# A change to a kernel

A Trainium2 kernel in raw Bass. Each change is traced through the code before it is run; then its result is given, and at the end why.

## The inputs

From the reference program:

~~~python
kernel_name = 'mk_gnn_preln_d4_gnn_r8_1a58f6'
~~~

The reference program's inputs, by name, type and shape:

~~~text
x: float32 [1250, 512]
src: int32 [40000]
dst: int32 [40000]
edge_attr_20: float32 [40000, 20]
edge_attr_4: float32 [40000, 4]
edge_type_32: int32 [40000]
edge_weight: float32 [40000]
edge_weight1: float32 [40000, 1]
L0_gnn_bases: float32 [8, 512, 512]
L0_gnn_w_comp: float32 [32, 8]
L0_gnn_h_bias: float32 [512]
L1_gnn_W1: float32 [512, 512]
L1_gnn_b1: float32 [512]
L1_gnn_W2: float32 [512, 512]
L1_gnn_b2: float32 [512]
L2_gnn_w_in2f_s: float32 [128, 32]
L2_gnn_w_in2f_v: float32 [128, 32]
L2_gnn_W1: float32 [20, 32]
L2_gnn_b1: float32 [32]
L2_gnn_W2: float32 [32, 192]
L2_gnn_b2: float32 [192]
L2_gnn_w_f2o1_s: float32 [64, 128]
L2_gnn_w_f2o1_v: float32 [64, 128]
L2_gnn_w_f2o2_s: float32 [128, 128]
L2_gnn_w_f2o2_v: float32 [128, 128]
L3_gnn_label: int32 [1]
L3_gnn_W1_l: float32 [512, 512]
L3_gnn_W1_r: float32 [512, 512]
L3_gnn_b1: float32 [512]
L3_gnn_W2_l: float32 [512, 512]
L3_gnn_W2_r: float32 [512, 512]
L3_gnn_b2: float32 [512]
~~~

## The kernel

This version passes the check below. Parts that the changes do not touch are left out, as marked.

~~~python
import concourse.bass as bass
from concourse import mybir
from contextlib import ExitStack
P = 128
NODES, FEAT, EDGES = 1250, 512, 40000
BLOCKS = -(-NODES // P)
LAST = NODES - (BLOCKS - 1) * P
KIN = FEAT // P
CHUNKS = 320
REAL_CHUNKS = -(-EDGES // P)
TAIL = EDGES - (REAL_CHUNKS - 1) * P
BASES, RELS = 8, 32
WIN = 16
WINDOWS = -(-NODES // WIN)
DSTP = WINDOWS * WIN
AWIN = WIN * BLOCKS
RING = 8
QUAD = 4
# ... lines 19 to 29 stand in the diff
EPS = 1e-5
COLS = [(0, 417), (417, 834), (834, 1250)]
ETS = 8
SLICES = CHUNKS // QUAD // ETS
assert EDGES // GROUP + BLOCKS <= GROUPS
# ... lines 35 to 39 left out
    def up(self):
        self.n = self.n + 1
        return 1
def graph_layers(nc, src, dst, etype, norm, attr, x, bases, w_comp, h_bias, g_w1, g_b1, g_w2, g_b2,
# ... lines 44 to 53 left out
    with ctx:
        def sb(scope, name, shape, dt):
            return scope.enter_context(nc.sbuf_tensor(name, shape, dt))
        def sem(name):
            return ctx.enter_context(nc.semaphore(name))
        ident = sb(ctx, "ident", [P, P], f32)
        ones = sb(ctx, "ones", [P, P], f32)
        below = sb(ctx, "below", [P, P], bf16)
        ones_b = sb(ctx, "ones_b", [P, P], bf16)
# ... lines 63 to 127 left out
        late = ExitStack()
        adj = sb(late, "adj", [P, BLOCKS, NODES], f32)
        xs = sb(late, "xs", [P, BLOCKS, FEAT], f32)
        hs = sb(late, "hs", [P, BLOCKS, FEAT], f32)
        gt = sb(late, "gt", [P, KIN, NODES], f32)
        ht = sb(late, "ht", [P, KIN, NODES], f32)
        wa = sb(late, "wa", [P, KIN, FEAT], f32)
        wb = sb(late, "wb", [P, KIN, FEAT], f32)
        b_a = sb(late, "b_a", [P, FEAT], f32)
        b_b = sb(late, "b_b", [P, FEAT], f32)
        low = sb(late, "low", [P, 2, FEAT], f32)
        deg = sb(late, "deg", [P, BLOCKS], f32)
        dis = sb(late, "dis", [P, BLOCKS], f32)
        inv = sb(late, "inv", [P, BLOCKS], f32)
        seg_i = sb(late, "seg_i", [1, GROUPS], i32)
        seg_f = sb(late, "seg_f", [1, GROUPS], f32)
# ... lines 144 to 170 stand in the diff
        def semaphores(names):
            return [sem(n) for n in names.split()]
        ld_tab, ld_wc, ld_bias, st_h, st_zero, ld_w12, ld_w2b, st_out, st_u, ld_mp, ld_mq, ld_x1 = semaphores(
            "ld_tab ld_wc ld_bias st_h st_zero ld_w12 ld_w2b st_out st_u ld_mp ld_mq ld_x1")
        ld_x = semaphores("ld_x0 ld_x1a ld_x2")
        ld_et = semaphores("ld_et0 ld_et1")
        ld_base = semaphores("ld_base0 ld_base1 ld_base2 ld_base3")
        ld_xt, st_xt = semaphores("ld_xt0 ld_xt1"), semaphores("st_xt0 st_xt1")
        ld_att, st_att = semaphores("ld_att0 ld_att1"), semaphores("st_att0 st_att1")
        ld_at = semaphores("ld_at0 ld_at1")
        st_o = semaphores("st_o0 st_o1")
        gathered = [sem(f"gathered{i}") for i in range(RING)]
        u_in = [sem(f"u_in{i}") for i in range(QUAD)]
        const, cnt_in, hit_ok, g_o, ga_o, z_zero, z_zero_a, et_hot, win_out, win_pe, cnt_pe, coef_pe, coef_ok, fit_ok = semaphores(
            "const cnt_in hit_ok g_o ga_o z_zero z_zero_a et_hot win_out win_pe cnt_pe coef_pe coef_ok fit_ok")
        ln_stat, ln_std, ln_rs, ln_h = semaphores("ln_stat ln_std ln_rs ln_h")
        idx_ok, spread_ok, z_pe, z_add = semaphores("idx_ok spread_ok z_pe z_add")
        g_idx, g_gath, g_spread, g_pe, g_add, edges_done = semaphores(
            "g_idx g_gath g_spread g_pe g_add edges_done")
        in_ok, rank_pe, rank_ok, cnt_zero = semaphores("in_ok rank_pe rank_ok cnt_zero")
        hot_ok, a_pe, a_add, ga_hot, ga_pe, ga_add, cnt_done = semaphores(
            "hot_ok a_pe a_add ga_hot ga_pe ga_add cnt_done")
        tile_pe, half_pe, o_free, o_done, att_ok = semaphores(
# ... lines 194 to 201 stand in the diff
        REAL_QUADS = -(-REAL_CHUNKS // QUAD)
        ATT_DONE = [16 * len([t for t in range(REAL_CHUNKS) if t // QUAD % 2 == par]) for par in range(2)]
        def steps(eng, n, first, last, body, skip=0):
            for i in range(skip, first):
                body(i)
            with eng.Fori(first, n - last) as i:
                body(i)
            for i in range(n - last, n):
                body(i)
# ... lines 211 to 223 stand in the diff
            return value if isinstance(value, int) else eng.to_reg(value)
        def after(eng, s, value):
            if not isinstance(value, int) or value > 0:
                eng.wait_ge(s, value)
        block = ctx.enter_context(nc.Block())
        @block.sync
        def _(sp):
# ... lines 231 to 255 left out
            def attributes(g, par, lap):
                after(sp, st_att[par], 16 * QUAD * lap)
# ... lines 258 to 265 left out
                sp.wait_ge(st_att[par], ATT_DONE[par])
            sp.wait_ge(cnt_zero, 2)
            for c in range(QUAD):
                h = slice(HID * c, HID * (c + 1))
# ... lines 270 to 289 stand in the diff
            sp.dma_start(qv_t, m_qv).then_inc(ld_mq, 16)
            sp.wait_ge(lin_ok, 2 * BLOCKS)
            for t, w in ((wa, s_w1l), (wb, s_w1r)):
                sp.dma_start(t[:, :, :], w.rearrange("(k p) f -> p k f", p=P)).then_inc(ld_w3, 16)
            for t, w in ((b_a, s_b1), (b_b, s_b2)):
                sp.dma_start(t[:, :], w.to_broadcast([P, FEAT])).then_inc(ld_w3, 16)
# ... lines 296 to 298 left out
            steps(sp, STEPS // QUAD // 2, 1, 0, sorted_pair, skip=1)
            sorted_quad(STEPS // QUAD - 1, 0)
# ... lines 301 to 309 left out
        def _(act):
            def ln_std_of(k, n):
                r = rows(n)
                act.wait_ge(ln_stat, BLOCKS * k + n + 1)
                nc.scalar.activation(std[0:r, n:n + 1], mv[0:r, n, 1:2], ACT.Sqrt, bias=epsb[0:r, :]).then_inc(ln_std, 1)
            def ln_h_of(k, n, src_t, dst_t):
                r = rows(n)
                act.wait_ge(ln_rs, BLOCKS * k + n + 1)
                nc.scalar.activation(dst_t[0:r, n, :], src_t[0:r, n, :], ACT.Relu, bias=nmr[0:r, n:n + 1],
                                     scale=rstd[0:r, n:n + 1]).then_inc(ln_h, 1)
# ... lines 320 to 328 left out
            nc.scalar.activation(zk[2], zk[0], ACT.Copy).then_inc(z_zero_a, 1)
            act.wait_ge(st_h, 16 * BLOCKS)
            nc.scalar.activation(zk[3], zk[0], ACT.Copy).then_inc(z_zero_a, 1)
            act.wait_ge(edges_done, 1)
            act.dma_start(bias0[:, :], h_bias.to_broadcast([P, FEAT])).then_inc(ld_bias, 16)
# ... lines 334 to 358 left out
            for t, w in ((b_a, g_b1), (b_b, g_b2)):
                act.dma_start(t[:, :], w.to_broadcast([P, FEAT])).then_inc(ld_w12, 16)
            act.wait_ge(half_pe, 2)
            act.wait_ge(cnt_done, 1)
            for s in range(5, BLOCKS):
                nc.scalar.activation(adj[:, s, :], cnt[:, s, 0:NODES], ACT.Copy).then_inc(adj_act, 1)
# ... lines 365 to 368 left out
            def evacuate_transposed(r, n):
                act.wait_ge(agg_pe, n_agg.n + 1)
                bank = ps[n_agg.n % 4]
# ... lines 372 to 375 left out
            def evacuate_aggregated():
                for a, b in COLS:
                    for k in range(KIN):
                        act.wait_ge(agg_pe, n_agg.n + 1)
                        bank = ps[n_agg.n % 4]
                        n_agg.up()
                        nc.scalar.activation(gt[:, k, a:b], bank[:, 0:b - a], ACT.Copy).then_inc(gt_ok, n_gt.up())
# ... lines 383 to 391 left out
            for n in range(BLOCKS + 1):
                if n < BLOCKS:
                    evacuate_transposed(rows(n), n)
                if n:
                    r = rows(n - 1)
                    act.wait_ge(u_pe, n)
                    nc.scalar.activation(u[0:r, (n - 1) // 4, (n - 1) % 4, :], ps[4 + (n - 1) % 2][0:r, 0:P], ACT.Copy,
                                         scale=scale_b).then_inc(u_ev, 1)
# ... lines 400 to 431 stand in the diff
                    m = n + 2
# ... lines 433 to 441 stand in the diff
                    r = rows(m)
                    bank = ps[2 + m % 2]
                    act.wait_ge(q_o, m + 1)
                    after(act, q_pe, m - 1)
                    nc.scalar.activation(ssp[:, m % 2, 0, 0:r], bank[:, 0:r], ACT.Abs, scale=scale_f).then_inc(act_o, 1)
# ... lines 447 to 457 stand in the diff
                for n in range(BLOCKS):
                    evacuate_transposed(rows(n), n)
                evacuate_aggregated()
                if lay == 0:
# ... lines 462 to 466 left out
        def _(pool):
# ... lines 468 to 486 left out
            def gather_ring(i, par, skip):
                for c in range(RING):
# ... lines 489 to 492 left out
                    used = in_reg(pool, i * 2 * RING + par * RING + c - RING + 1)
                    pool.wait_ge(fit_ok, 1)
                    if not skip:
                        pool.wait_ge(z_pe, used)
# ... lines 497 to 507 left out
            with pool.Else():
                with pool.Fori(0, REAL_CHUNKS) as c:
                    used = in_reg(pool, c * WINDOWS + 1)
                    pool.wait_ge(fit_ok, 1)
                    pool.wait_ge(g_add, used)
# ... lines 513 to 523 left out
            def scatter_quad(g, par, lap, tail):
                at_i = att[:, par, :, :].bitcast(i32)
                loaded, copied = in_reg(pool, lap * 16 + 16), in_reg(pool, g + 1)
                pool.wait_ge(rank_ok, 1)
                pool.wait_ge(ld_att[par], loaded)
# ... lines 529 to 548 left out
                           allow_small_or_imprecise_dtypes=True)
            nc.gpsimd.memset(w1_blk[:, :], 0.0)
            nc.gpsimd.memset(w2_blk[:, :], 0.0).then_inc(cnt_zero, 1)
            pool.wait_ge(st_u, 16 * BLOCKS)
# ... lines 553 to 561 stand in the diff
                    nc.gpsimd.indirect_dma_start(
                        out=u[:, s8 % QUAD, c, :], out_offset=None, in_=u_rows,
                        in_offset=bass.IndirectOffsetOnAxis(ap=at_i[:, c, DSTC:DSTC + 1], axis=0))\
                        .then_inc(u_in[s8 % QUAD], 16)
            for st in range(8):
                gather_dst(st, st % 2, st % 8)
            with pool.Fori(1, STEPS // 8) as i:
                for s8 in range(8):
                    gather_dst(i * 8 + s8, s8 % 2, s8)
            for st in range(STEPS // 8 * 8, STEPS):
                gather_dst(st, st % 2, st % 8)
        @block.tensor
        def _(pe):
            mm = nc.tensor.matmul
            pe.wait_ge(const, 2)
            pe.wait_ge(win_out, 1)
            mm(ps[5][:, 0:CHUNKS], ones[0:1, :], win_f[0:1, :], start=True, stop=True).then_inc(win_pe, 1)
            pe.wait_ge(cnt_in, 1)
            mm(ps[6][0:1, 0:1], inside[:, 0:1], ones[:, 0:1], start=True, stop=True).then_inc(cnt_pe, 1)
            pe.wait_ge(ld_wc, 16 * QUAD)
            for j in range(CHUNKS // QUAD // ETS):
# ... lines 583 to 585 left out
                for g in range(ETS):
                    last = mm(ps[j % 5][:, g * QUAD * BASES:(g + 1) * QUAD * BASES], et_1[:, j % 2, g * P:(g + 1) * P],
                              wc_blk[:, :], start=True, stop=True)
                last.then_inc(coef_pe, 1)
# ... lines 590 to 592 left out
            def add_edges(bank, h_slot, s_of):
                for k in range(KIN):
                    last = mm(bank[:, k * P:(k + 1) * P], gath[:, h_slot, k * P:(k + 1) * P],
# ... lines 596 to 616 left out
            for k in range(BLOCKS):
                pe.wait_ge(in_ok, k + 1)
                mm(ps[5][:, 0:CHUNKS], below[:, :], in_blk, start=True, stop=True)
                mm(ps[6][:, 0:CHUNKS], ones_b[:, :], in_blk, start=True, stop=True).then_inc(rank_pe, 1)
# ... lines 621 to 652 left out
            for n in range(BLOCKS):
                r = rows(n)
                for s in range(BLOCKS):
                    last = mm(ps[7][0:r, n:n + 1], adj[0:rows(s), s, n * P:n * P + r], ones[0:rows(s), 0:1],
                              start=(s == 0), stop=(s == BLOCKS - 1))
            last.then_inc(deg_pe, 1)
            n_agg, n_lin = Count(), Count()
            ready = Count()
            def transpose_block(n):
                r = rows(n)
                after(pe, gt_ok, n_agg.n - 3)
                bank = ps[n_agg.n % 4]
                n_agg.up()
                for k in range(KIN):
                    last = nc.tensor.transpose(bank[:, k * P:k * P + r], hs[0:r, n, k * P:(k + 1) * P], ident[0:r, 0:r])
                last.then_inc(agg_pe, 1)
            def aggregate(h_sem, h_base):
                for j, (a, b) in enumerate(COLS):
                    for k in range(KIN):
                        after(pe, gt_ok, n_agg.n - 3)
                        bank = ps[n_agg.n % 4]
                        n_agg.up()
                        for s in range(BLOCKS):
                            if j == 0 and k == 0:
                                pe.wait_ge(h_sem, h_base + s + 1)
                            last = mm(bank[:, 0:b - a], hs[0:rows(s), s, k * P:(k + 1) * P], adj[0:rows(s), s, a:b],
                                      start=(s == 0), stop=(s == BLOCKS - 1))
                        last.then_inc(agg_pe, 1)
            def product(n, t, w):
                r = rows(n)
                after(pe, lin_ok, n_lin.n - 3)
                bank = ps[4 + n_lin.n % 4]
                n_lin.up()
                for k in range(KIN):
                    last = mm(bank[0:r, :], t[:, k, n * P:n * P + r], w[:, k, :], start=(k == 0), stop=(k == KIN - 1))
                last.then_inc(lin_pe, 1)
# ... lines 689 to 698 left out
            pe.wait_ge(ld_mp, 16 * 15)
            for n in range(BLOCKS + 1):
                if n < BLOCKS:
# ... lines 702 to 704 left out
                    bank = ps[n_agg.n % 4]
                    n_agg.up()
                    nc.tensor.transpose(bank[:, 0:r], hs[0:r, n, 0:P], ident[0:r, 0:r])
                    for c in range(3):
                        last = nc.tensor.transpose(bank[:, (c + 1) * P:(c + 1) * P + r], hs[0:r, n, P + c:FEAT:3],
                                                   ident[0:r, 0:r])
                    last.then_inc(agg_pe, 1)
                if n:
# ... lines 713 to 715 left out
                        pe.wait_ge(lin_ok, 2 * BLOCKS)
                    after(pe, u_ev, m - 1)
                    for j in range(4):
                        last = mm(ps[4 + m % 2][0:r, j * HID:(j + 1) * HID], ht[:, j, m * P:m * P + r],
# ... lines 720 to 746 stand in the diff
                        after(pe, m_add, 2 * st + g - 3)
                        for c in range(2):
                            last = mm(ps[4 + 2 * par + g][:, 0:MSG], hot[:, par, 2 * g + c, :], msg[:, par, 2 * g + c, :],
# ... lines 750 to 756 stand in the diff
                if n + 2 < BLOCKS:
# ... lines 758 to 766 stand in the diff
                    r = rows(m)
# ... lines 768 to 778 stand in the diff
                    r = rows(n)
                    bank = ps[4 + n % 2]
                    pe.wait_ge(q_ok, n + 1)
                    after(pe, q_x, n)
                    mm(bank[0:r, 0:P], sv_t[:, n % 2, 0, 0:r], qs_t, start=True, stop=True)
                    for c in range(3):
                        last = mm(bank[0:r, (c + 1) * P:(c + 2) * P], sv_t[:, n % 2, c + 1, 0:r], qv_t,
                                  start=True, stop=True)
                    last.then_inc(q_pe, 1)
            for lay in range(2):
                for n in range(BLOCKS):
                    if lay == 0:
                        pe.wait_ge(ln_h, 3 * BLOCKS + n + 1)
                        if n == 0:
                            pe.wait_ge(q_act, BLOCKS)
                            pe.wait_ge(q_x, BLOCKS + 1)
# ... lines 795 to 805 left out
        def _(dve):
            v = nc.vector
            n_v = Count()
            def layernorm(k, src_t, ready, scaled=False):
                at_stat, at_std = {}, {}
                for i in range(BLOCKS + 3):
# ... lines 812 to 828 left out
                    if i >= 3:
                        n, r = i - 3, rows(i - 3)
                        dve.wait_ge(dve_o, at_std[n])
                        v.tensor_scalar(nmr[0:r, n:n + 1], mv[0:r, n, 0:1], rstd[0:r, n:n + 1], -1.0,
                                        ALU.mult, ALU.mult).then_inc(ln_rs, 1)
# ... lines 834 to 1041 left out
            for n in range(BLOCKS):
# ... lines 1043 to 1046 left out
                last = v.tensor_tensor(diag, diag, ident[0:r, 0:r], ALU.add)
            last.then_inc(adj_ok, 1)
            v.memset(seg_g[:, :], float(GROUP)).then_inc(dve_o, n_v.up())
            dve.wait_ge(dve_o, n_v.n)
            v.tensor_tensor_scan(seg_f[:, :], ones[0:1, 0:1].to_broadcast([1, GROUPS]), seg_g[:, :], -float(GROUP),
                                 ALU.mult, ALU.add).then_inc(dve_o, n_v.up())
# ... lines 1053 to 1059 left out
            v.tensor_scalar(seg_i[:, :], seg_g[:, :], float(MSG), None, ALU.mult).then_inc(dve_o, n_v.up())
# ... lines 1061 to 1064 left out
            v.tensor_scalar(inv[:, :], deg[:, :], -1.0, 1.0, ALU.add, ALU.max).then_inc(dve_o, n_v.up())
# ... lines 1066 to 1072 left out
            def add_bias(k):
                for n in range(BLOCKS):
                    r = rows(n)
                    dve.wait_ge(ln_h, BLOCKS * k + n + 1)
                    v.tensor_tensor(xs[0:r, n, :], xs[0:r, n, :], b_b[0:r, :], ALU.add).then_inc(dve_o, n_v.up())
# ... lines 1078 to 1083 left out
            for n in range(BLOCKS):
                r = rows(n)
                bank = lin_bank(n)
                if n >= 2:
                    dve.wait_ge(act_h, n - 1)
                v.scalar_tensor_tensor(low[0:r, n % 2, :], bank[0:r, :], dis[0:r, n:n + 1], b_a[0:r, :], ALU.mult, ALU.add)\
                    .then_inc(lin_ok, 1)
            for n in range(BLOCKS):
                r = rows(n)
                bank = lin_bank(BLOCKS + n)
                v.scalar_tensor_tensor(xs[0:r, n, :], bank[0:r, :], dis[0:r, n:n + 1], xs[0:r, n, :], ALU.mult, ALU.add)\
# ... lines 1095 to 1153 stand in the diff
                    else:
                        seg_at[0] = load4(seg_i[0:1, bass.ds(st * 2 - 2, QUAD)], MSG * (BLOCKS - 1))
                if not (isinstance(st, int) and st < 1):
                    add_groups(st - 1, 1 - par, seg_at[0][0:2] if par == 0 else seg_at[0][2:4])
            def add_groups(st, par, seg):
                for g in range(2):
                    dve.wait_ge(m_pe, 2 * st + g + 1)
                    dve.wait_ge(m_add, 2 * st + g)
                    a = agg[:, bass.ds(seg[g], MSG)]
# ... lines 1163 to 1172 stand in the diff
                    dve.wait_ge(q_act, m + 1)
                    after(dve, q_pe, m - 1)
                    v.scalar_tensor_tensor(sv_t[:, m % 2, 0, 0:r], ssp[:, m % 2, 0, 0:r], -LOG2, ssp[:, m % 2, 2, 0:r],
                                           ALU.add, ALU.add).then_inc(q_ok, 1)
                if n >= 0:
                    r = rows(n)
                    bank = ps[4 + n % 2]
                    dve.wait_ge(q_pe, n + 1)
                    v.scalar_tensor_tensor(xs[0:r, n, 0:P], bank[0:r, 0:P], P ** -0.5, xs[0:r, n, 0:P],
                                           ALU.mult, ALU.add)
                    xv = xs[0:r, n, P:FEAT].rearrange("p (d c) -> p c d", c=3)
                    v.scalar_tensor_tensor(xv, bank[0:r, P:FEAT].rearrange("p (c d) -> p c d", c=3), P ** -0.5, xv,
                                           ALU.mult, ALU.add).then_inc(q_x, 1)
            layernorm(3, xs, lambda n: dve.wait_ge(q_x, n + 2))
            dve.wait_ge(ld_w3, 64)
            add_bias(3)
            for lay in range(2):
                for n in range(BLOCKS):
                    r = rows(n)
                    unit = 2 * BLOCKS * (lay + 1) + 2 * n
                    bank = lin_bank(unit)
# ... lines 1194 to 1201 left out
                    bank = lin_bank(unit + 1)
                    dve.wait_ge(lin_ok, unit + 1)
                    v.tensor_tensor(low[0:r, n % 2, :], low[0:r, n % 2, :], bank[0:r, :], ALU.add).then_inc(lin_ok, 1)
def kernel(x, src, dst, edge_attr_20, edge_attr_4, edge_type_32, edge_weight, edge_weight1, L0_gnn_bases, L0_gnn_w_comp,
# ... lines 1206 to 1220 left out
    arrays = dict(
# ... lines 1222 to 1228 left out
        m_b2=np.asarray(L2_gnn_b2).reshape(HID, 6)[:, order].T.reshape(1, 4 * HID),
        m_os=L2_gnn_w_f2o1_s, m_ov=L2_gnn_w_f2o1_v, m_qs=L2_gnn_w_f2o2_s, m_qv=L2_gnn_w_f2o2_v,
# ... lines 1231 to 1242 left out
~~~

## The check

Each version is built for the chip and then run in the instruction-level simulator with its race detector on. The run must end, and the outputs must be finite and agree with the reference within bounds. A version can fail by a data race, a semaphore race, a deadlock, NaN or inf, wrong values, a read of memory that it has not written, or a refusal by the build. The simulator fills memory that was never written with NaN and refuses most reads of bytes that still belong to an earlier tile.

## Change 1, to the kernel above

~~~diff
--- before.py
+++ after.py
@@ -19,11 +19,12 @@
 GROUP = 2 * P
 STEPS = 84
 GROUPS = 2 * STEPS
+RADIALS = STEPS // QUAD
 SLOTS = GROUPS * GROUP
 ROW = 32
 YCOL, RCUT, DSTC, SRCC = 20, 24, 25, 26
 RAD, HID = 20, 32
-MSG = 320
+MSG = 256
 PADDST = 4096
 LOG2 = 0.6931471805599453
 IS3 = 3.0 ** -0.5
@@ -144,27 +145,31 @@
         seg_g = sb(late, "seg_g", [1, GROUPS], f32)
         at = sb(late, "at", [P, 2, QUAD, 2, 2 * ROW], f32)
         u = sb(late, "u", [P, QUAD, QUAD, P], f32)
-        ey = sb(late, "ey", [P, 2, QUAD, 3, 2 * HID], f32)
         py = sb(late, "py", [P, 2, QUAD, 2 * HID], f32)
+        vy = sb(late, "vy", [P, QUAD, 3, HID], f32)
+        v_sum = sb(late, "v_sum", [P, QUAD, HID], f32)
+        sw = sb(late, "sw", [P, QUAD, HID], f32)
         msg = sb(late, "msg", [P, 2, QUAD, MSG], f32)
         hot = sb(late, "hot", [P, 2, QUAD, P], f32)
-        yr = sb(late, "yr", [P, 4, QUAD, 4], f32)
-        at_t = sb(late, "at_t", [P, 2, P], f32)
-        soft = sb(late, "soft", [P, 2, 3, P], f32)
-        hid = sb(late, "hid", [P, 2, P], f32)
+        yr = sb(late, "yr", [P, 2, QUAD * QUAD, 4], f32)
+        src_of = sb(late, "src_of", [P, 2, QUAD * QUAD, 1], f32)
+        at_t = sb(late, "at_t", [P, QUAD * P], f32)
+        soft = sb(late, "soft", [P, 2, QUAD * P], f32)
+        hid = sb(late, "hid", [P, 2, QUAD * P], f32)
         iota_h = sb(late, "iota_h", [P, P], f32)
         w1_blk = sb(late, "w1_blk", [P, P], f32)
         w2_blk = sb(late, "w2_blk", [P, QUAD * P], f32)
         b1_c = sb(late, "b1_c", [P, 1], f32)
-        b2_f = sb(late, "b2_f", [1, 2, P], f32)
-        b2_r = sb(late, "b2_r", [1, 3, P], bf16)
+        b2_f = sb(late, "b2_f", [3, 2, P], f32)
+        b2_r = sb(late, "b2_r", [3, P], bf16)
+        b2_p = sb(late, "b2_p", [3, 3, P], bf16)
         ws_t = sb(late, "ws_t", [P, HID], f32)
         wv_t = sb(late, "wv_t", [P, HID], f32)
         late.close()
         agg = gt[:, :, :].rearrange("p k n -> p (k n)")[:, 0:BLOCKS * MSG]
         flat = ht[:, :, :].rearrange("p k n -> p (k n)")
         os_t, ov_t, qs_t, qv_t = (flat[:, P * i:P * (i + 1)] for i in range(4))
-        agg_t = flat[:, 4 * P:10 * P].rearrange("p (a j n) -> p a j n", a=2, j=3)
+        agg_t = flat[:, 4 * P:8 * P].rearrange("p (a j n) -> p a j n", a=2, j=2)
         sv_t = flat[:, 10 * P:18 * P].rearrange("p (a j n) -> p a j n", a=2, j=4)
         ssp = flat[:, 18 * P:24 * P].rearrange("p (a j n) -> p a j n", a=2, j=3)
         ps = [ctx.enter_context(nc.psum_tensor(f"ps{i}", [P, 512], f32)) for i in range(8)]
@@ -194,8 +199,8 @@
             "tile_pe half_pe o_free o_done att_ok")
         adj_act, adj_ok, deg_pe, deg_ok, deg_sq, agg_pe, gt_ok, lin_pe, lin_ok, act_h = semaphores(
             "adj_act adj_ok deg_pe deg_ok deg_sq agg_pe gt_ok lin_pe lin_ok act_h")
-        u_pe, u_ev, t_pe, t_act, h_pe, h_act, h_ok, w_pe, e_ok, y_ok, p_ok, m_ok, m_pe, m_add, pre_ok = semaphores(
-            "u_pe u_ev t_pe t_act h_pe h_act h_ok w_pe e_ok y_ok p_ok m_ok m_pe m_add pre_ok")
+        u_pe, u_ev, t_pe, t_act, h_pe, h_act, h_ok, w_pe, y_ok, p_ok, v_ok, m_ok, m_pe, m_add, pre_ok = semaphores(
+            "u_pe u_ev t_pe t_act h_pe h_act h_ok w_pe y_ok p_ok v_ok m_ok m_pe m_add pre_ok")
         q_t, q_ev, q_o, q_act, q_ok, q_pe, q_x = semaphores("q_t q_ev q_o q_act q_ok q_pe q_x")
         dve_o, act_o = semaphores("dve_o act_o")
         ld_w3, ld_w4 = semaphores("ld_w3 ld_w4")
@@ -211,13 +216,17 @@
         def valid(st):
             return not isinstance(st, int) or 0 <= st < STEPS
         def message_steps(eng, body):
-            for st in range(-3, 8):
-                body(st, st % 2, st % 8)
+            for st in range(-QUAD, 8):
+                body(st, st // QUAD, st % 2, st % 8)
             with eng.Fori(1, STEPS // 8) as i:
                 for s8 in range(8):
-                    body(i * 8 + s8, s8 % 2, s8)
+                    body(i * 8 + s8, i * 2 + s8 // QUAD, s8 % 2, s8)
             for st in range(STEPS // 8 * 8, STEPS):
-                body(st, st % 2, st % 8)
+                body(st, st // QUAD, st % 2, st % 8)
+        def more(r):
+            return not isinstance(r, int) or r < RADIALS
+        def loaded(r, rpar):
+            return (r - rpar) * 8 + 16
         def lap16(st, s):
             return 2 * (st - s) + 16 * (s // 8) + 16
         def in_reg(eng, value):
@@ -270,20 +279,21 @@
                 sp.dma_start(w1_blk[HID * c:HID * c + RAD, h], m_w1).then_inc(ld_mp, 16)
                 sp.dma_start(w2_blk[h, P * c:P * (c + 1)], m_w2).then_inc(ld_mp, 16)
                 sp.dma_start(b1_c[h, :], m_b1).then_inc(ld_mp, 16)
-            sp.dma_start(b2_f[0:1, 0, :], m_b2).then_inc(ld_mp, 16)
+            sp.dma_start(b2_f[:, 0, :], m_b2.to_broadcast([3, P])).then_inc(ld_mp, 16)
             sp.dma_start(ws_t[:, :], m_ws).then_inc(ld_mp, 16)
             sp.dma_start(wv_t[:, :], m_wv).then_inc(ld_mp, 16)
             def sorted_quad(qn, par):
-                after(sp, m_ok, QUAD * (qn - 1))
+                if not isinstance(qn, int) or qn >= 2:
+                    sp.wait_ge(u_in[QUAD - 1], 64 * (qn - 1))
+                    sp.wait_ge(t_pe, qn - 1)
+                    sp.wait_ge(y_ok, qn - 1)
                 sp.dma_start(at[:, par, :, :, :].rearrange("p s g w -> p (s g) w"),
                              slots[bass.ds(qn * QUAD * 2 * GROUP, QUAD * 2 * GROUP), :].rearrange(
                                  "(s p c) w -> p s (c w)", p=P, c=2)).then_inc(ld_at[par], 16)
             for qn in range(2):
                 sorted_quad(qn, qn)
             sp.wait_ge(u_ev, BLOCKS)
-            for i in range(QUAD):
-                a = min(i, 1)
-                sp.dma_start(os_t[HID * i:HID * (i + 1), :], m_os[HID * a:HID * (a + 1), :]).then_inc(ld_mq, 16)
+            sp.dma_start(os_t[0:2 * HID, :], m_os).then_inc(ld_mq, 16)
             for i in range(2):
                 sp.dma_start(ov_t[2 * HID * i:2 * HID * (i + 1), :], m_ov).then_inc(ld_mq, 16)
             sp.dma_start(qs_t, m_qs).then_inc(ld_mq, 16)
@@ -400,32 +410,34 @@
                     act.wait_ge(u_ev, n)
                     act.dma_start(u_rows[(n - 1) * P:(n - 1) * P + r, :], u[0:r, (n - 1) // 4, (n - 1) % 4, :])\
                         .then_inc(st_u, 16)
-            def radial(st, par, s8):
-                if valid(st + 3):
-                    act.wait_ge(t_pe, st + 4)
-                    after(act, h_pe, st + 2)
-                    nc.scalar.activation(at_t[:, 1 - par, :], ps[2][:, 0:P], ACT.Copy).then_inc(t_act, 1)
-                if valid(st + 2):
-                    act.wait_ge(h_pe, st + 3)
-                    after(act, h_ok, st + 1)
-                    nc.scalar.activation(soft[:, par, 0, :], ps[3][:, 0:P], ACT.Abs, bias=b1_c[:, :]).then_inc(act_o, 1)
-                    nc.scalar.activation(soft[:, par, 2, :], ps[3][:, 0:P], ACT.Relu, bias=b1_c[:, :]).then_inc(h_act, 1)
-                    act.wait_ge(act_o, 2 * (st + 2) + 1)
-                    nc.scalar.activation(soft[:, par, 1, :], soft[:, par, 0, :], ACT.Exp, scale=-1.0).then_inc(act_o, 1)
-                    act.wait_ge(act_o, 2 * (st + 2) + 2)
-                    nc.scalar.activation(soft[:, par, 0, :], soft[:, par, 1, :], ACT.Ln, bias=1.0).then_inc(h_act, 1)
+            def radial(st, r, par, s8):
                 if valid(st + 1):
+                    rn, rpar = (r + (s8 + 1) // QUAD - s8 // QUAD, (s8 + 1) // QUAD % 2)
                     act.wait_ge(w_pe, st + 2)
-                    act.wait_ge(y_ok, st + 2)
+                    act.wait_ge(y_ok, rn + 1)
                     after(act, m_ok, st)
                     for c in range(QUAD):
-                        for y in range(3):
-                            last = nc.scalar.activation(ey[:, 1 - par, c, y, :], ps[1 - par][:, c * P + 64:c * P + 128],
-                                                        ACT.Copy, scale=yr[:, (s8 + 1) % 4, c, 1 + y:2 + y])
-                    last.then_inc(e_ok, 1)
+                        q = (s8 + 1) % QUAD * QUAD + c
+                        last = nc.scalar.activation(py[:, 1 - par, c, :], ps[1 - par][:, c * P:c * P + 2 * HID],
+                                                    ACT.Copy, scale=yr[:, rpar, q, 0:1])
+                    last.then_inc(p_ok, 1)
+                if more(r + 1) and s8 % QUAD == 0:
+                    act.wait_ge(t_pe, r + 2)
+                    after(act, h_pe, r + 1)
+                    nc.scalar.activation(at_t[:, :], ps[2][:, :], ACT.Copy).then_inc(t_act, 1)
+                if more(r + 1) and s8 % QUAD == 1:
+                    act.wait_ge(h_pe, r + 2)
+                    after(act, h_ok, r + 1)
+                    nc.scalar.activation(soft[:, 0, :], ps[3][:, :], ACT.Abs, bias=b1_c[:, :]).then_inc(act_o, 1)
+                    nc.scalar.activation(soft[:, 1, :], ps[3][:, :], ACT.Relu, bias=b1_c[:, :])
+                    act.wait_ge(act_o, 2 * (r + 1) + 1)
+                    nc.scalar.activation(soft[:, 0, :], soft[:, 0, :], ACT.Exp, scale=-1.0).then_inc(act_o, 1)
+                if more(r + 1) and s8 % QUAD == 2:
+                    act.wait_ge(act_o, 2 * (r + 1) + 2)
+                    nc.scalar.activation(soft[:, 0, :], soft[:, 0, :], ACT.Ln, bias=1.0).then_inc(h_act, 1)
             act.wait_ge(ld_mp, 16 * 15)
             message_steps(act, radial)
-            act.wait_ge(ld_mq, 16 * 8)
+            act.wait_ge(ld_mq, 16 * 5)
             scale_f = (2 * HID) ** -0.5
             for n in range(-2, BLOCKS):
                 if n + 2 < BLOCKS:
@@ -433,9 +445,8 @@
                     r = rows(m)
                     act.wait_ge(q_t, m + 1)
                     after(act, q_o, m - 1)
-                    nc.scalar.activation(agg_t[:, m % 2, 0:2, 0:r],
-                                         ps[m % 2][:, 0:2 * P].rearrange("p (j n) -> p j n", j=2)[:, :, 0:r], ACT.Copy)
-                    nc.scalar.activation(agg_t[0:2 * HID, m % 2, 2, 0:r], ps[m % 2][0:2 * HID, 2 * P:2 * P + r], ACT.Copy)\
+                    nc.scalar.activation(agg_t[:, m % 2, :, 0:r],
+                                         ps[m % 2][:, 0:2 * P].rearrange("p (j n) -> p j n", j=2)[:, :, 0:r], ACT.Copy)\
                         .then_inc(q_ev, 1)
                 if 0 <= n + 1 < BLOCKS:
                     m = n + 1
@@ -447,11 +458,11 @@
                     nc.scalar.activation(ssp[:, m % 2, 2, 0:r], bank[:, 0:r], ACT.Relu, scale=scale_f)
                     for c in range(3):
                         nc.scalar.activation(sv_t[:, m % 2, c + 1, 0:r],
-                                             (bank if c % 2 == 0 else ps[6 + m % 2])[:, (c + 1) * P:(c + 1) * P + r],
+                                             (bank if c % 2 else ps[6 + m % 2])[:, (c + 1) * P:(c + 1) * P + r],
                                              ACT.Copy, scale=scale_f)
-                    act.wait_ge(act_o, 2 * STEPS + 2 * m + 1)
+                    act.wait_ge(act_o, 2 * RADIALS + 2 * m + 1)
                     nc.scalar.activation(ssp[:, m % 2, 1, 0:r], ssp[:, m % 2, 0, 0:r], ACT.Exp, scale=-1.0).then_inc(act_o, 1)
-                    act.wait_ge(act_o, 2 * STEPS + 2 * m + 2)
+                    act.wait_ge(act_o, 2 * RADIALS + 2 * m + 2)
                     nc.scalar.activation(ssp[:, m % 2, 0, 0:r], ssp[:, m % 2, 1, 0:r], ACT.Ln, bias=1.0).then_inc(q_act, 1)
             layernorm(3, xs, hs)
             for lay in range(2):
@@ -553,9 +564,9 @@
             def gather_dst(st, par, s8):
                 if not valid(st):
                     return
-                loaded, used = in_reg(pool, lap16(st, s8)), in_reg(pool, st - QUAD + 1)
+                there, used = in_reg(pool, lap16(st, s8)), in_reg(pool, st - QUAD + 1)
                 pool.wait_ge(st_u, 16 * BLOCKS)
-                pool.wait_ge(ld_at[s8 // QUAD], loaded)
+                pool.wait_ge(ld_at[s8 // QUAD], there)
                 after(pool, m_ok, used)
                 at_i = at[:, s8 // QUAD, s8 % QUAD, :, :].rearrange("p g (c w) -> p (g c) w", c=2).bitcast(i32)
                 for c in range(QUAD):
@@ -720,27 +731,30 @@
                                   (ws_t if j == 0 else wv_t)[:, :], start=True, stop=True)
                     last.then_inc(u_pe, 1)
             pe.wait_ge(pre_ok, 2)
-            def message(st, par, s8):
-                if valid(st + 3):
-                    sl = (s8 + 3) % 8
-                    pe.wait_ge(ld_at[sl // QUAD], lap16(st + 3, s8 + 3))
-                    after(pe, t_act, st + 3)
-                    if isinstance(st, int) and st == -3:
+            def message(st, r, par, s8):
+                if valid(st + 1):
+                    rn, rpar = (r + (s8 + 1) // QUAD - s8 // QUAD, (s8 + 1) // QUAD % 2)
+                    pe.wait_ge(h_ok, rn + 1)
+                    after(pe, m_ok, st)
+                    q = (s8 + 1) % QUAD
+                    mm(ps[1 - par][:, :], ones_b[0:3, :], b2_r[:, :].unsqueeze(1).broadcast_to([3, QUAD, P]),
+                       start=True, stop=False)
+                    mm(ps[1 - par][:, :], hid[:, rpar, q * P:(q + 1) * P], w2_blk[:, :], start=False, stop=True)\
+                        .then_inc(w_pe, 1)
+                if more(r + 1) and s8 % QUAD == 0:
+                    rpar = (s8 // QUAD + 1) % 2
+                    pe.wait_ge(ld_at[rpar], loaded(r + 1, rpar))
+                    after(pe, t_act, r + 1)
+                    if isinstance(r, int) and r < 0:
                         pe.wait_ge(u_ev, BLOCKS)
-                    nc.tensor.transpose(ps[2][:, 0:P], at[:, sl // QUAD, sl % QUAD, :, :].rearrange("p g w -> p (g w)"),
-                                        ident[:, :]).then_inc(t_pe, 1)
-                if valid(st + 2):
-                    pe.wait_ge(t_act, st + 3)
-                    after(pe, h_act, 2 * (st + 2))
-                    mm(ps[3][:, 0:P], w1_blk[:, :], at_t[:, par, :], start=True, stop=True).then_inc(h_pe, 1)
-                if valid(st + 1):
-                    pe.wait_ge(h_ok, st + 2)
-                    after(pe, e_ok, st)
-                    after(pe, p_ok, st)
-                    mm(ps[1 - par][:, :], ones_b[0:1, :], b2_r[0:1, 0:1, :].broadcast_to([1, QUAD, P]), start=True, stop=False)
-                    mm(ps[1 - par][:, :], ones_b[0:1, :], b2_r[0:1, 1:2, :].broadcast_to([1, QUAD, P]), start=False, stop=False)
-                    mm(ps[1 - par][:, :], ones_b[0:1, :], b2_r[0:1, 2:3, :].broadcast_to([1, QUAD, P]), start=False, stop=False)
-                    mm(ps[1 - par][:, :], hid[:, 1 - par, :], w2_blk[:, :], start=False, stop=True).then_inc(w_pe, 1)
+                    for q in range(QUAD):
+                        last = nc.tensor.transpose(ps[2][:, q * P:(q + 1) * P],
+                                                   at[:, rpar, q, :, :].rearrange("p g w -> p (g w)"), ident[:, :])
+                    last.then_inc(t_pe, 1)
+                if more(r + 1) and s8 % QUAD == 1:
+                    pe.wait_ge(t_act, r + 2)
+                    after(pe, h_act, r + 1)
+                    mm(ps[3][:, :], w1_blk[:, :], at_t[:, :], start=True, stop=True).then_inc(h_pe, 1)
                 if valid(st):
                     pe.wait_ge(m_ok, st + 1)
                     for g in range(2):
@@ -750,7 +764,7 @@
                                       start=(c == 0), stop=(c == 1))
                         last.then_inc(m_pe, 1)
             message_steps(pe, message)
-            pe.wait_ge(ld_mq, 16 * 8)
+            pe.wait_ge(ld_mq, 16 * 5)
             pe.wait_ge(m_add, GROUPS)
             pe.wait_ge(q_x, 1)
             for n in range(-2, BLOCKS):
@@ -758,9 +772,9 @@
                     m = n + 2
                     r = rows(m)
                     after(pe, q_ev, m - 1)
-                    for j, (a, b) in enumerate(((0, 128), (128, 256), (256, 320))):
-                        last = nc.tensor.transpose(ps[m % 2][0:b - a, j * P:j * P + r], agg[0:r, m * MSG + a:m * MSG + b],
-                                                   ident[0:r, 0:r])
+                    for j in range(2):
+                        last = nc.tensor.transpose(ps[m % 2][:, j * P:j * P + r],
+                                                   agg[0:r, m * MSG + j * P:m * MSG + (j + 1) * P], ident[0:r, 0:r])
                     last.then_inc(q_t, 1)
                 if 0 <= n + 1 < BLOCKS:
                     m = n + 1
@@ -768,11 +782,11 @@
                     bank = ps[2 + m % 2]
                     pe.wait_ge(q_ev, m + 1)
                     after(pe, q_act, m - 1)
-                    mm(bank[:, 0:r], os_t, agg_t[:, m % 2, 0, 0:r], start=True, stop=True)
-                    for c in range(3):
-                        h = slice(2 * HID * (c % 2), 2 * HID * (c % 2 + 1))
-                        to = bank if c % 2 == 0 else ps[6 + m % 2]
-                        last = mm(to[:, (c + 1) * P:(c + 1) * P + r], ov_t[h, :], agg_t[h, m % 2, 1 + c // 2, 0:r],
+                    mm(bank[:, 0:r], os_t[0:2 * HID, :], agg_t[0:2 * HID, m % 2, 0, 0:r], start=True, stop=True)
+                    for c in (1, 0, 2):
+                        h = slice(2 * HID * (1 - c % 2), 2 * HID * (2 - c % 2))
+                        to = bank if c % 2 else ps[6 + m % 2]
+                        last = mm(to[:, (c + 1) * P:(c + 1) * P + r], ov_t[h, :], agg_t[h, m % 2, (c + 1) // 2, 0:r],
                                   start=True, stop=True)
                     last.then_inc(q_o, 1)
                 if n >= 0:
@@ -1095,59 +1109,75 @@
                     .then_inc(lin_ok, 1)
             layernorm(2, xs, lambda n: dve.wait_ge(lin_ok, BLOCKS + n + 1))
             dve.wait_ge(ld_mp, 16 * 15)
-            b2, left = b2_f[0:1, 0, :], b2_f[0:1, 1, :]
-            v.tensor_copy(b2_r[0:1, 0, :], b2).then_inc(dve_o, n_v.up())
-            dve.wait_ge(dve_o, n_v.n)
-            v.tensor_tensor(left, b2, b2_r[0:1, 0, :], ALU.subtract).then_inc(dve_o, n_v.up())
-            dve.wait_ge(dve_o, n_v.n)
-            v.tensor_copy(b2_r[0:1, 1, :], left).then_inc(dve_o, n_v.up())
-            dve.wait_ge(dve_o, n_v.n)
-            v.tensor_tensor(b2_r[0:1, 2, :], left, b2_r[0:1, 1, :], ALU.subtract).then_inc(pre_ok, 1)
+            b2, left = b2_f[:, 0, :], b2_f[:, 1, :]
+            v.tensor_copy(b2_p[:, 0, :], b2).then_inc(dve_o, n_v.up())
+            dve.wait_ge(dve_o, n_v.n)
+            v.tensor_tensor(left, b2, b2_p[:, 0, :], ALU.subtract).then_inc(dve_o, n_v.up())
+            dve.wait_ge(dve_o, n_v.n)
+            v.tensor_copy(b2_p[:, 1, :], left).then_inc(dve_o, n_v.up())
+            dve.wait_ge(dve_o, n_v.n)
+            v.tensor_tensor(b2_p[:, 2, :], left, b2_p[:, 1, :], ALU.subtract).then_inc(dve_o, n_v.up())
+            dve.wait_ge(dve_o, n_v.n)
+            v.tensor_scalar(b2_r[:, :], b2_p[:, 0, :], ident[0:3, 0:1], None, ALU.mult).then_inc(dve_o, n_v.up())
+            for i in (1, 2):
+                dve.wait_ge(dve_o, n_v.n)
+                v.scalar_tensor_tensor(b2_r[:, :], b2_p[:, i, :], ident[0:3, i:i + 1], b2_r[:, :], ALU.mult, ALU.add)\
+                    .then_inc(dve_o, n_v.up())
+            dve.wait_ge(dve_o, n_v.n)
+            dve.sem_inc(pre_ok, 1)
             v.memset(agg, 0.0).then_inc(pre_ok, 1)
             for n in range(BLOCKS):
                 diag = adj[0:rows(n), n, n * P:n * P + rows(n)]
                 last = v.tensor_tensor(diag, diag, ident[0:rows(n), 0:rows(n)], ALU.subtract)
             last.then_inc(adj_ok, 1)
-            def slot_words(s8, a, b):
-                s8 = s8 % 8
-                return at[:, s8 // QUAD, s8 % QUAD, :, :].rearrange("p g (c w) -> p (g c) w", c=2)[:, :, a:b]
+            def slot_words(rpar, a, b):
+                return at[:, rpar, :, :, :].rearrange("p s g (c w) -> p (s g c) w", c=2)[:, :, a:b]
             def messages(st, par, s8):
                 us = u[:, s8 % QUAD, :, 0:HID]
                 uv = u[:, s8 % QUAD, :, HID:P].rearrange("p c (y f) -> p c y f", y=3)
-                v_in = msg[:, par, :, P:MSG].rearrange("p c (y f) -> p c y f", y=3)
+                out_v = msg[:, par, :, 2 * HID:MSG].rearrange("p c (y f) -> p c y f", y=3)
+                w = ps[par][:, :].rearrange("p (c w) -> p c w", c=QUAD)
+                rpar, q = s8 // QUAD % 2, s8 % QUAD * QUAD
+                y = yr[:, rpar, q:q + QUAD, 1:4].unsqueeze(3).broadcast_to([P, QUAD, 3, HID])
+                after(dve, m_ok, st)
+                dve.wait_ge(u_in[s8 % QUAD], 64 * (s8 // QUAD) + 64 + (st - s8) * 16)
+                v.tensor_tensor(vy[:, :, :, :], uv, y, ALU.mult).then_inc(v_ok, 1)
                 after(dve, m_pe, 2 * st - 2)
                 v.tensor_tensor(hot[:, par, :, :], iota_h[:, :].unsqueeze(1).broadcast_to([P, QUAD, P]),
-                                slot_words(s8, SRCC, SRCC + 1).broadcast_to([P, QUAD, P]), ALU.is_equal)
+                                src_of[:, rpar, q:q + QUAD, :].broadcast_to([P, QUAD, P]), ALU.is_equal)
+                dve.wait_ge(v_ok, st * 4 + 1)
+                v.tensor_tensor(v_sum[:, :, :], vy[:, :, 0, :], vy[:, :, 1, :], ALU.add).then_inc(v_ok, 1)
                 dve.wait_ge(p_ok, st + 1)
-                dve.wait_ge(u_in[s8 % QUAD], 64 * (s8 // QUAD) + 64 + (st - s8) * 16)
+                v.tensor_tensor(out_v[:, :, :, HID:2 * HID],
+                                py[:, par, :, HID:2 * HID].unsqueeze(2).broadcast_to([P, QUAD, 3, HID]), uv, ALU.mult)
+                dve.wait_ge(v_ok, st * 4 + 2)
+                v.tensor_tensor(v_sum[:, :, :], v_sum[:, :, :], vy[:, :, 2, :], ALU.add).then_inc(v_ok, 1)
+                v.tensor_tensor(sw[:, :, :], w[:, :, 3 * HID:P], us, ALU.mult).then_inc(v_ok, 1)
                 v.tensor_tensor(msg[:, par, :, 0:HID], py[:, par, :, 0:HID], us, ALU.mult)
-                v.tensor_tensor(v_in[:, :, :, HID:2 * HID],
-                                py[:, par, :, HID:2 * HID].unsqueeze(2).broadcast_to([P, QUAD, 3, HID]), uv, ALU.mult)
-                v.tensor_tensor(msg[:, par, :, HID:P].rearrange("p c (y f) -> p c y f", y=3),
-                                ey[:, par, :, :, 0:HID], uv, ALU.mult)
-                v.tensor_tensor(v_in[:, :, :, 0:HID], ey[:, par, :, :, HID:2 * HID],
-                                us.unsqueeze(2).broadcast_to([P, QUAD, 3, HID]), ALU.mult).then_inc(m_ok, 1)
+                dve.wait_ge(v_ok, st * 4 + 3)
+                v.tensor_tensor(msg[:, par, :, HID:2 * HID], w[:, :, 2 * HID:3 * HID], v_sum[:, :, :], ALU.mult)
+                dve.wait_ge(v_ok, st * 4 + 4)
+                v.tensor_tensor(out_v[:, :, :, 0:HID], sw[:, :, :].unsqueeze(2).broadcast_to([P, QUAD, 3, HID]), y,
+                                ALU.mult).then_inc(m_ok, 1)
             seg_at = {}
-            def message(st, par, s8):
+            def message(st, r, par, s8):
+                rpar = (s8 // QUAD + 1) % 2
+                if more(r + 1) and s8 % QUAD == 3:
+                    dve.wait_ge(h_act, r + 2)
+                    after(dve, w_pe, st - QUAD + 1)
+                    v.scalar_tensor_tensor(hid[:, rpar, :], soft[:, 0, :], -LOG2, soft[:, 1, :],
+                                           ALU.add, ALU.add).then_inc(h_ok, 1)
                 if valid(st):
                     messages(st, par, s8)
-                if valid(st + 2):
-                    dve.wait_ge(h_act, 2 * (st + 3))
-                    after(dve, w_pe, st + 1)
-                    v.scalar_tensor_tensor(hid[:, par, :], soft[:, par, 0, :], -LOG2, soft[:, par, 2, :],
-                                           ALU.add, ALU.add).then_inc(h_ok, 1)
-                    after(dve, e_ok, st - 1)
-                    dve.wait_ge(ld_at[(s8 + 2) % 8 // QUAD], lap16(st + 2, s8 + 2))
-                    v.tensor_tensor(yr[:, (s8 + 2) % 4, :, :], slot_words(s8 + 2, YCOL, YCOL + 4),
-                                    slot_words(s8 + 2, RCUT, RCUT + 1).broadcast_to([P, QUAD, 4]), ALU.mult)\
+                if more(r + 1) and s8 % QUAD == 0:
+                    dve.wait_ge(ld_at[rpar], loaded(r + 1, rpar))
+                    if not isinstance(r, int) or r >= 1:
+                        dve.wait_ge(m_ok, st)
+                        dve.wait_ge(p_ok, st)
+                    v.tensor_copy(src_of[:, rpar, :, :], slot_words(rpar, SRCC, SRCC + 1))
+                    v.tensor_tensor(yr[:, rpar, :, :], slot_words(rpar, YCOL, YCOL + 4),
+                                    slot_words(rpar, RCUT, RCUT + 1).broadcast_to([P, QUAD * QUAD, 4]), ALU.mult)\
                         .then_inc(y_ok, 1)
-                if valid(st + 1):
-                    dve.wait_ge(e_ok, st + 2)
-                    dve.wait_ge(y_ok, st + 2)
-                    v.tensor_tensor(py[:, 1 - par, :, :],
-                                    ps[1 - par][:, :].rearrange("p (c w) -> p c w", c=QUAD)[:, :, 0:2 * HID],
-                                    yr[:, (s8 + 1) % 4, :, 0:1].broadcast_to([P, QUAD, 2 * HID]), ALU.mult)\
-                        .then_inc(p_ok, 1)
                 if s8 % 2 == 0 and valid(st):
                     if isinstance(st, int) and st == 0:
                         seg_at[0] = [None, None] + list(load4(seg_i[0:1, 0:QUAD], MSG * (BLOCKS - 1))[0:2])
@@ -1163,10 +1193,8 @@
                     v.tensor_tensor(a, a, ps[4 + 2 * par + g][:, 0:MSG], ALU.add).then_inc(m_add, 1)
             message_steps(dve, message)
             add_groups(STEPS - 1, (STEPS - 1) % 2, load4(seg_i[0:1, GROUPS - QUAD:GROUPS], MSG * (BLOCKS - 1))[2:4])
-            dve.wait_ge(ld_mq, 16 * 8)
-            for a, b in ((HID, 2 * HID), (2 * HID, P)):
-                last = v.tensor_scalar(os_t[a:b, :], os_t[a:b, :], IS3, None, ALU.mult)
-            last.then_inc(q_x, 1)
+            dve.wait_ge(ld_mq, 16 * 5)
+            v.tensor_scalar(os_t[HID:2 * HID, :], os_t[HID:2 * HID, :], IS3, None, ALU.mult).then_inc(q_x, 1)
             for n in range(-1, BLOCKS):
                 if n + 1 < BLOCKS:
                     m, r = n + 1, rows(n + 1)
~~~

### Trace

1. Hunks, in order.
 - Constants: RADIALS=21, MSG 320→256.
 - Buffers: `ey` gone; `vy`, `v_sum`, `sw`, `src_of`, `b2_p` new; `yr`, `at_t`, `soft`, `hid` reshaped; `agg_t` is 4P:8P.
 - Semaphores: `e_ok` out, `v_ok` in.
 - `message_steps` runs from st=-4 and passes r; `more` and `loaded` are new.
 - SP: `b2_f` on three rows, new waits in `sorted_quad`, one `os_t` load.
 - ACT `radial`: `py` made here, radial net once per quad; `ssp` counts use RADIALS.
 - Pool: a local is renamed.
 - PE: one bias matmul with K=3, four transposes into ps[2], 512-wide matmul into ps[3].
 - PE tail: two transposes, c order (1,0,2).
 - DVE: `b2_r` build, `messages`, quad-wide `hid`/`yr`/`src_of`, one IS3 scale.

2. Space per partition in bytes: `ey` -6144, `msg` -2048, `b2_r` -512; `soft` +1024, `hid` +3072, `at_t` +1024, `yr` +256, `src_of` +128, `vy` +1536, `v_sum` and `sw` +1024, `b2_p` +768. Net is about +128. Small.

3. Layout of MSG. Columns 0:64 are scalar, 64:128 v0, 128:192 v1, 192:256 v2. After two transposes, `agg_t` j=0 holds scalar on rows 0:64 and v0 on 64:128; j=1 holds v1 and v2. For c=1, h=0:64 and j=1 (v1); c=0 has h=64:128, j=0 (v0); c=2 has h=64:128, j=1 (v2). Rows 0:64 write `bank`, rows 64:128 write ps[6+m%2], so two row tiles never share a bank, as the Trainium skill's PSUM page requires. ACT reads with the same `c % 2` choice. `os_t` rows 32:64 carry IS3, matching the summed `v_sum` column. `ld_mq` is 1+2+1+1=5; `ld_mp` remains 12+3=15. All agree.

4. Bias split. `b2_r` row i takes piece i through `ident[0:3, i]`; each step waits on `dve_o`, and `dve.sem_inc(pre_ok, 1)` follows a wait for the last write. With `ones_b[0:3]` the three pieces sum. Values and order hold.

5. Radial pipeline, first trips. At st=-4 (r=-1, s8=4): PE rpar=0, `loaded(0,0)=16`, transposes, t_pe=1; ACT copies `at_t`, t_act=1. At st=-3: h_pe=1, then Abs (act_o=1), Relu, Exp (act_o=2). At st=-2: Ln waits act_o≥2, h_act=1. At st=-1: DVE waits h_act≥1 and writes `hid[0]`, h_ok=1; PE waits h_ok≥1, w_pe=1; ACT waits w_pe≥1 and y_ok≥1, p_ok=1. At st=0 DVE needs p_ok≥1. No cycle.

6. Middle trip r=2, st=8..11. PE transposes quad 3 with `loaded(3,1)=32`, the second load of slot 1. SP's load of quad 3 needs u_in[3]≥128, t_pe≥2, y_ok≥2, all from quads 0 and 1. `hid[1]` at st=11 waits w_pe≥8, so quad 1 has been read. `soft` waits h_ok≥3, `at_t` waits h_pe≥3, ps[3] waits h_act≥3. Last: st=79 makes the `hid` of quad 20; at r=20 `more(21)` is false; w_pe and p_ok stop at 84. Counts meet.

7. Banks 0 and 1. PE writes ps[1-par] for st+1 after m_ok≥st; that includes DVE's reads for st-1, and DVE had waited p_ok for ACT's read. DVE reads `w` in ps[par] only after `p_ok` ≥ st+1, when ACT has finished that bank. Each DVE instruction has one PSUM input. No collision.

8. Is `at` overwritten early? Readers are now PE (t_pe), DVE's `src_of` and `yr` (y_ok covers both on the in-order queue), and Pool's gathers. The old wait `m_ok` covered every gather of quad qn-2; the new one names only `u_in[QUAD - 1]`. The gathers of the quad's steps 0 to 2 signal u_in[0..2]. The step-3 gather's own waits (`st_u`, `ld_at`, and m_ok of the previous quad) do not name those three. By the DMA page, descriptors are made on Pool and each DMA there completes separately; offsets serve to form addresses, and Pool issues the step-3 gather after the others. Whether the offset read is charged to issue or to completion is not settled by the code. An open exposure, possible rather than certain.

9. Are `yr` and `src_of` complete before DVE's own reads? `yr` for quad 0 is written at st=-4 with `.then_inc(y_ok, 1)`. At st=0 `messages` runs `after(dve, m_ok, st)`, which emits nothing for 0, then waits u_in[0]≥64, then `vy` reads `yr[:, 0, 0:4, 1:4]`. Next comes `hot`, reading `src_of[:, 0, 0:4]`; its `after(dve, m_pe, -2)` also emits nothing.

10. Does another wait carry y_ok to DVE before these reads? The wait h_act≥1 at st=-1 leads to ACT's Ln, h_pe, t_act, t_pe, ld_at: no y_ok there. u_in[0] leads to Pool's st_u and ld_at: none. ACT's first y_ok wait (st=-1) feeds p_ok, yet DVE's `p_ok` wait stands after `vy` and `hot`. SP's y_ok wait belongs to qn=2. So only queue order stands between the write and the reads, with the `hid` instruction between. The Trainium skill's VectorE page says the DRAIN does not make same-engine read-after-write safe, though one intervening instruction removed the stale read measured there. A checker of ordering need not credit that; the removed code did wait `dve.wait_ge(y_ok, st + 2)` before reading `yr`.

11. Later trips of that pair: st=1 waits m_ok≥1, whose instruction follows `yr` on DVE; quad 1, written at st=0, is read at st=4 after m_ok≥4. Only the first trip is bare. Reuse is covered: quad r+1's write at st=4r waits m_ok≥4r and p_ok≥4r. Inside `messages`, `v_ok` rises 1 to 4 per step and its waits are 4st+1 to 4st+4, each before its reader.

12. Weighing. Arithmetic, counts, banks and progress close. Two orderings stay unproved: the st=0 reads of `yr` and `src_of`, bare on every schedule, and the gathers' offset reads against the reload of `at`. The first comes earlier and involves no semaphore path at all, so a race report is the likeliest failure; a checker that credits the in-order queue would let the version pass.

Verdict before the run: it fails with a data race (chance of passing: 46 in 100).

### Result

The version failed with a data race.

~~~text
RaceCondition: Single-core race (core 0)
READ(yr) without proper synchronization with prior op WRITE(yr) which is DVE instruction #1810, but this READ is only synchronized with DVE instructions through #1798.
Prior Instruction I-7141 : DVE TensorTensor out=[dt.float32@yr_set:[[128, 128], [1, 64]]] in=[dt.float32@at_set+20:[[1024, 128], [32, 16], [1, 4]], dt.float32@at_set+24:[[1024, 128], [32, 16], [0, 4]]] op=AluOpType.mult  update:S[y_ok]++1
Current Instruction I-7145 : DVE TensorTensor wait:S[u_in0]>=64 out=[dt.float32@vy_set:[[384, 128], [1, 384]]] in=[dt.float32@u_set+32:[[2048, 128], [128, 4], [1, 96]], dt.float32@yr_set+1:[[128, 128], [4, 4], [1, 3], [0, 32]]] op=AluOpType.mult  update:S[v_ok]++1
~~~

## Trying a fix

Steps 9 and 10 found this. WRITE(yr), I-7141, is DVE #1810 and raises `y_ok`; the reading `vy` product, I-7145, waits only for `u_in0` at 64, and its DVE ordering reaches #1798. The repair must put `y_ok` at 1 before trip 0's first read, covering `src_of` too.

~~~diff
--- before.py
+++ after.py
@@ -1141,4 +1141,6 @@
                 y = yr[:, rpar, q:q + QUAD, 1:4].unsqueeze(3).broadcast_to([P, QUAD, 3, HID])
                 after(dve, m_ok, st)
+                if isinstance(st, int) and st == 0:
+                    dve.wait_ge(y_ok, 1)
                 dve.wait_ge(u_in[s8 % QUAD], 64 * (s8 // QUAD) + 64 + (st - s8) * 16)
                 v.tensor_tensor(vy[:, :, :, :], uv, y, ALU.mult).then_inc(v_ok, 1)
~~~

The wait sits before `vy` and `hot` at st=0. `y_ok` reached 1 at st=-4 from the same queue, so no deadlock is added; the copy into `src_of` precedes that increment. Later quads are ordered by `m_ok`. No buffer or count changes. The remaining risk is a fault hidden behind this one, chiefly the reload of `at` after only `u_in[QUAD - 1]`, while gathers of steps 0 to 2 have other semaphores. A pass is likelier than not. Chance of passing: 77 in 100.

The patched version passed the check.

The run confirms the wait on `y_ok`; the patched version was not run on a chip. It cures the fault: `vy` and `hot` at st=0 now stand behind a counted increment that the `yr` write raises. That `src_of` needed the wait was not tested alone. The reload of `at` stays as step 8 left it.

## Why change 1 failed

The rule comes from the message: for this checker queue order alone is not enough to order a DVE read after an earlier DVE write. At `st=0` the new `vy` product reads `yr` with no wait before it that leads back to the `yr` write.

In the kernel before, DVE's own `yr` read followed `dve.wait_ge(y_ok, st + 2)`, removed with the `py` block, and `hot` read `at` itself, not a DVE-made copy.

On a chip the `hid` instruction lies between write and read. The VectorE page measures one intervening DVE op as removing the stale read, so likely only the checker objects. That was measured on other instructions and is not run here.

The trace in hindsight. Steps 9 and 10 decided it, and step 11 rightly limits it to the first trip.

Rechecked: +128 bytes, `ld_mp` 15, `ld_mq` 5, 32 from `loaded(3,1)`, the 84 steps.

The message settles step 12's doubt whether the checker credits the in-order queue: by itself it does not order this read. Step 8's exposure, gather offsets against the reload of `at`, stands unchanged in the patched version, so this check does not object to it; for the chip it stays open.

To carry over. When an engine's read of its own earlier write moves ahead of the wait that used to cover it, trace the first trip, where waits on a count of 0 emit nothing, and look for a semaphore path from write to read.
